# A change to a kernel

A Trainium2 kernel in raw Bass for eight cores. Each change is traced through the code before it is run; then its result is given, and at the end why.

## The inputs

From the reference program:

~~~python
kernel_name = 'mk_adj_preln_d4_adj_r2_cc2d4e'
~~~

The reference program's inputs, by name, type and shape, before any split over the cores:

~~~text
x: float32 [8, 1024, 128]
adj: float32 [8, 1024, 1024]
L0_gnn_eps: float32 [1]
L0_gnn_W1: float32 [128, 256]
L0_gnn_b1: float32 [256]
L0_gnn_W2: float32 [256, 128]
L0_gnn_b2: float32 [128]
L1_gnn_W: float32 [128, 128]
L1_gnn_b: float32 [128]
L2_gnn_W_q: float32 [128, 128]
L2_gnn_W_k: float32 [128, 128]
L2_gnn_W_v: float32 [128, 128]
L2_gnn_W_e: float32 [8, 1]
L2_gnn_W_o: float32 [128, 128]
L3_gnn_W: float32 [4, 128, 128]
L3_gnn_w1: float32 [4, 128]
L3_gnn_b1: float32 [4]
L3_gnn_w2: float32 [4, 128]
L3_gnn_b2: float32 [4]
L3_gnn_alpha: float32 [4]
L3_gnn_bias: float32 [4, 128]
~~~

## The kernel

This version passes the check below. Parts that the changes do not touch are left out, as marked.

~~~python
from contextlib import ExitStack
import numpy as np
import concourse.bass as bass
from concourse import mybir
F32 = mybir.dt.float32
BF16 = mybir.dt.bfloat16
I32 = mybir.dt.int32
ALU = mybir.AluOpType
ACT = mybir.ActivationFunctionType
AX = mybir.AxisListType
P = 128
MASKED = -1.0e30
PENALTY = 1.0e9
LN_EPS = 1e-5
TINY = 1e-20
LEAK = 0.2
def graph_layers(nc, x_in, adj_rows, adj_cols, early_in, late_in, w3_rows_in, out, scratch, shifts, rho_row, sizes):
    _, T, D = x_in.shape
    N = T * P
    C1, H, H3 = sizes["hidden"] // P, sizes["heads"], sizes["gat_heads"]
    HD = D // H
    HALF = 512
    NH = N // HALF
    PARTS = 3
    KS = 6 * HD
    RING = 8
    SCALE = float(HD) ** -0.5
    HT = T // 2
    LN_ACT = T - 2
    WARM = (10, 14, 20, 14, 4, 18, 3)
    assert D == P and NH == 2 and H == 8 and T == 8 and H3 == 4
    uses, count = {}, [0] * 4
    def use(unit, *key):
        uses[key] = (unit, count[unit])
        count[unit] += 1
# ... lines 36 to 48 left out
    DIRECT = 2
    MAX_ORDER = [0, 2, 3, 4, 1, 5, 6, 7]
# ... lines 51 to 56 left out
    FOLDS = 6
# ... lines 58 to 62 left out
    use(3, "pv", 1)
    BLOCKS = [(j, g) for j in range(T) for g in range(2)]
    HG = H // 2
    for j, g in BLOCKS:
        for h in range(HG * g, HG * g + HG):
            use(h % 2, "score", j, h)
    for k in range(NH):
        use(k, "oN", k)
    for k in range(NH):
        use(2 + k, "oT", k)
    for k in range(NH):
        use(k, "wo", k)
    use(2, "hT", 3)
    use(3, "f12")
    use(2, "f2t")
    use(2, "f2b")
    use(2, "ca")
    for t in range(T):
        use((t + 1) % 2, "fts", t)
    use(3, "rho")
    for c in range(T // 2):
        use(3, "base", c)
    for h in range(H3):
        use(h % 2, "acc", h)
    VW = P + 1
    ACC_W = VW + 1
    ACC_PARTS = [(0, 1, 2), (3, 4, 5), (6, 7)]
    with ExitStack() as ctx:
        def sb(name, shape, dt=F32):
            return ctx.enter_context(nc.sbuf_tensor(name, shape, dt))
        def sem(name):
            return ctx.enter_context(nc.semaphore(name))
        U = [ctx.enter_context(nc.psum_tensor(f"U{i}", [P, N], F32)) for i in range(4)]
        fields = {}
        def pack(tensor, widths):
            at = 0
            for name, width in widths.items():
                fields[name] = tensor[:, at:at + width]
                at += width
            assert at == tensor.shape[1]
# ... lines 103 to 111 left out
        bgr, wec, b31c, b32c, alc = (fields[k] for k in ("bg", "we", "b31", "b32", "alpha"))
# ... lines 113 to 127 left out
        val, expo, elu_total = adjN[:, 4, :], adjN[:, 5, :], adjN[:, 6, :]
        adjT = sb("adjT", [P, T, N])
        pm = sb("pm", [P, 2 * 2 * N])
        hb = pm[:, :].rearrange("p (t c) -> p t c", t=T)
# ... lines 132 to 137 left out
        V_END = T * H3 * VW
        vals = s32[:, 0:V_END].rearrange("p (t h d) -> p t h d", t=T, h=H3)
# ... lines 140 to 152 left out
        hT = sb("hT", [P, N])
        tmpT = sb("tmpT", [P, N])
        caT = sb("caT", [P, N])
# ... lines 156 to 158 left out
        RD = len(rd)
# ... lines 160 to 173 left out
        sm3 = sb("sm3", [P, 3, H3])
        f2p, f2x, cb = sm3[:, 0, :], sm3[:, 1, :], sm3[:, 2, :]
        f2top = f2x[0:H3, 0:1]
        r1 = sb("r1", [P, H3, T])
# ... lines 178 to 218 left out
        tile_used = sem("tile_used")
        f2_part = sem("f2_part")
        rho_small = sem("rho_small")
        rho_clipped = sem("rho_clipped")
        rho_out = sem("rho_out")
        rho_in = [sem(f"rho_in{h}") for h in range(H3)]
        decays = sem("decays")
        d_ready = sem("d_ready")
        k_ready = sem("k_ready")
        hb_ready = sem("hb_ready")
        rd_ready = sem("rd_ready")
        mixed = sem("mixed")
        ones_col = sem("ones_col")
        acc_part = sem("acc_part")
        val_ready = sem("val_ready")
        exp_ready = sem("exp_ready")
        elu_done = sem("elu_done")
        block = ctx.enter_context(nc.Block())
        def wait_full(eng, *key):
            u, n = uses[key]
            eng.wait_ge(full[u], n + 1)
            return U[u]
        def wait_free(*key):
            u, n = uses[key]
            nc.tensor.wait_ge(free[u], n + 1)
            return U[u]
        def wait_read(eng, *key):
            u, n = uses[key]
            eng.wait_ge(free[u], n + 2)
        def wait_fold(eng, h, step):
            eng.wait_ge(folded, fold_order.index((h, step)) + 1)
        def apart(eng):
            eng.sem_inc(passed, 1)
        def wait_normalised(eng, i, t):
            if t < LN_ACT:
                eng.wait_ge(h_ready, i * LN_ACT + t + 1)
            else:
                eng.wait_ge(h_rest, i + 1)
        def freed(ins, *key):
            return ins.then_inc(free[uses[key][0]], 1)
        def filled(ins, *key):
            return ins.then_inc(full[uses[key][0]], 1)
        E0 = T * H
        W0 = T * H + T
        def sums_of(h, part):
            u, at = (U[h % 2], (part[0] // 3) * HALF) if part[0] < 6 else (U[2], (h % 2) * HALF)
            return u[:, at:at + len(part) * ACC_W].rearrange("p (t c) -> p t c", c=ACC_W)[:, :, P]
        def acc_of(h, t):
            if t < 6:
                at = (t // 3) * HALF + (t % 3) * ACC_W
                return U[h % 2][:, at:at + VW]
            at = (h % 2) * HALF + (t - 6) * ACC_W
            return U[2][:, at:at + VW]
        @block.sync
        def _(sp):
            for k in range(2):
                c = slice(k * HT, (k + 1) * HT)
                sp.dma_start(xin[:, c, :], x_in[:, c, :]).then_inc(x_loaded[k], 16)
            sp.dma_start(early[:, :], early_in).then_inc(early_loaded, 16)
            for t in range(T):
                sp.dma_start(adjT[:, t, :], adj_cols[t]).then_inc(cols_in[t], 16)
            for t in range(T):
                sp.dma_start(adjN[:, t, :], adj_rows[t]).then_inc(rows_in[t], 16)
            sp.dma_start(late[:, :], late_in).then_inc(late_loaded, 16)
            sp.dma_start(ring[:, 2, :], w3_rows_in).then_inc(w3v_loaded, 16)
            for s in range(2):
                sp.wait_ge(parts_ready, s + 1)
                sp.dma_start(scratch[s].rearrange("k r n -> r k n"), parts[:, s, :, :]).then_inc(parts_out, 16)
            sp.wait_ge(parts_out, 32)
            for s, dst in ((0, qs), (1, ks)):
                src = scratch[s].rearrange("k (h d) n -> k d h n", h=H)
                order = (0, 0, 0, 1, 1, 2) if s == 0 else (0, 1, 2, 0, 1, 0)
                for i, k in enumerate(order):
                    sp.dma_start(dst[i * HD:(i + 1) * HD, :, :], src[k]).then_inc(stacked, 16)
            for c in range(2):
                wait_read(sp, "maxT", c)
                sp.dma_start(shifts[c * 4 * N:(c + 1) * 4 * N].rearrange("(k p) -> k p", p=P), mrow[:, c, :]).then_inc(shift_out, 16)
                sp.wait_ge(shift_out, 16 * c + 16)
                sp.dma_start(qs[KS:KS + 1, 4 * c:4 * c + 4, :].rearrange("a h n -> a (h n)"),
                             shifts[c * 4 * N:(c + 1) * 4 * N].unsqueeze(0)).then_inc(shift_in[c], 16)
            wait_read(sp, "rho")
            sp.dma_start(rho_row.rearrange("(k p) -> k p", p=P), rho_rows).then_inc(rho_out, 16)
            sp.wait_ge(rho_out, 16)
            for h in range(H3):
                sp.dma_start(rho[h], rho_row[h * N:(h + 1) * N].unsqueeze(0).to_broadcast([P, N])).then_inc(rho_in[h], 16)
            for k, part in enumerate(ACC_PARTS):
                c = slice(part[0], part[-1] + 1)
                sp.wait_ge(out_ready, k + 1)
                sp.dma_start(out[:, c, :], elu_total.rearrange("p (t d) -> p t d", t=T)[:, c, :]).then_inc(x_stored, 16)
            sp.wait_ge(x_stored, len(ACC_PARTS) * 16)
        @block.gpsimd
        def _(pool):
            nc.gpsimd.memset(ident[:, :], 0.0).then_inc(setup_pool, 1)
            nc.gpsimd.memset(one, 1.0).then_inc(setup_pool, 1)
            nc.gpsimd.memset(mhalf, -0.5).then_inc(setup_pool, 1)
            nc.gpsimd.memset(minus_one, -1.0).then_inc(setup_pool, 1)
            pool.wait_ge(setup_pool, 4)
            nc.gpsimd.affine_select(out=ident[:, :], in_=ident[:, :], compare_op=ALU.not_equal, fill=1.0,
                                    base=0, pattern=[[-1, P]], channel_multiplier=1).then_inc(setup_pool, 1)
            pool.wait_ge(setup_pool, 5)
            def norm(k, between=None):
                for half in range(2):
                    c = slice(half * HT, half * HT + HT)
                    pool.wait_ge(ln_var, 2 * k + half + 1)
                    nc.gpsimd.tensor_tensor(rstd[:, c], ve[:, c], mhalf[:, c], ALU.pow).then_inc(ln_rstd, 1)
                    if half == 0 and between:
                        between()
            def degree_power(k):
                c = slice(k * HT, (k + 1) * HT)
                pool.wait_ge(deg_ok, k + 1)
                nc.gpsimd.tensor_tensor(dpos[:, c], degc[:, c], mhalf[:, c], ALU.pow).then_inc(deg_power, 1)
# ... lines 330 to 334 left out
            wait_normalised(pool, 0, T - 1)
            nc.gpsimd.tensor_tensor(xin[:, :, :], xin[:, :, :], b2r.unsqueeze(1).to_broadcast([P, T, P]), ALU.add).then_inc(x_based, 1)
            degree_power(0)
            norm(1, between=lambda: degree_power(1))
# ... lines 339 to 347 left out
            for j in range(T):
# ... lines 349 to 352 left out
                apart(pool)
                nc.gpsimd.tensor_scalar(m0[:, :], adjT[:, j, :], 0.0, MASKED, ALU.is_equal, ALU.mult).then_inc(m0_ready, 1)
                pool.wait_ge(m0_ready, j + 1)
                if j >= 2:
# ... lines 357 to 369 left out
            for t in range(T):
                nc.gpsimd.tensor_tensor(hb[:, t, :].rearrange("p (h d) -> p h d", h=H3), b3r,
                                        hN[:, t, :].unsqueeze(1).to_broadcast([P, H3, P]), ALU.add).then_inc(hb_ready, 1)
        @block.scalar
        def _(act):
            def normalise(k, src):
                for t in range(LN_ACT):
                    if t % HT == 0:
                        act.wait_ge(ln_coef, 2 * k + t // HT + 1)
                    nc.scalar.activation(hN[:, t, :], src[:, t, :], ACT.Relu, bias=nm[:, t:t + 1],
                                         scale=rstd[:, t:t + 1]).then_inc(h_ready, 1)
            def to_sbuf(dst, *key):
                u = wait_full(act, *key)
                freed(nc.scalar.activation(dst, u[:, :], ACT.Copy), *key)
            def to_sbuf_halves(dst, *key):
                u = wait_full(act, *key)
                nc.scalar.activation(dst[:, 0:HALF], u[:, 0:HALF], ACT.Copy).then_inc(half_out, 1)
                freed(nc.scalar.activation(dst[:, HALF:N], u[:, HALF:N], ACT.Copy), *key)
            def row_sum(t):
                act.wait_ge(rows_in[t], 16)
                nc.scalar.activation(dump, adjN[:, t, :], ACT.Copy, accum_out=asum[:, t:t + 1]).then_inc(plain_sum, 1)
                act.wait_ge(plain_sum, t + 1)
            def exp_sum(t):
                act.wait_ge(adj_max, t + 1)
                nc.scalar.activation(dump, adjN[:, t, :], ACT.Exp, bias=namax[:, t:t + 1],
                                     accum_out=esum[:, t:t + 1]).then_inc(adj_sum, 1)
                act.wait_ge(adj_sum, t + 1)
            def shift_row(c):
                u = wait_full(act, "maxT", c)
                freed(nc.scalar.activation(mrow[:, c, :], u[0:4 * T, 0:P], ACT.Copy), "maxT", c)
# ... lines 400 to 403 left out
            row_sum(3)
            act.wait_ge(early_loaded, 16)
            for c in range(C1):
                u = wait_full(act, "hid", c)
                freed(nc.scalar.activation(hid[:, c, :], u[:, :], ACT.Relu, bias=b1c[:, c:c + 1]), "hid", c)
            for t in range(HT, T):
# ... lines 410 to 417 left out
            to_sbuf_halves(hT, "hT", 2)
            u = wait_full(act, "q")
            nc.scalar.activation(parts[:, 0, 0, :], u[:, :], ACT.Copy, scale=SCALE)
            freed(nc.scalar.activation(tmpT[:, :], u[:, :], ACT.Copy, scale=SCALE), "q")
            u = wait_full(act, "v")
            freed(nc.scalar.activation(va[:, :, :, 0:HD], u[:, :].rearrange("p (t h d) -> p t h d", t=T, h=H), ACT.Copy), "v")
            for h in range(H):
                if h >= 2:
                    wait_fold(act, h - 2, FOLDS - 1)
                for t in MAX_ORDER:
                    if t >= DIRECT:
# ... lines 429 to 432 left out
            for b, (j, g) in enumerate(BLOCKS):
                for h4 in range(HG):
                    n = b * HG + h4
                    wait_read(act, "score", j, HG * g + h4)
                    nc.scalar.activation(ring[:, n % RING, :], ring[:, n % RING, :], ACT.Exp).then_inc(weights, 1)
            for k in range(NH):
                u = wait_full(act, "pv", 1)
                c = slice(k * HALF, (k + 1) * HALF)
                ins = nc.scalar.activation(hT[:, c], u[:, c], ACT.Copy)
                if k == 0:
                    ins.then_inc(pv_half, 1)
                else:
                    freed(ins, "pv", 1)
            def exp_adj(j):
                act.wait_ge(d_ready, j + 1)
                act.wait_ge(tile_used, E0 + j - RING + 1)
                nc.scalar.activation(ring[:, j, :], adjT[:, j, :], ACT.Exp).then_inc(weights, 1)
            def penalty(j):
                act.wait_ge(weights, E0 + j + 1)
                nc.scalar.activation(adjT[:, j, :], adjT[:, j, :], ACT.Exp, scale=PENALTY).then_inc(k_ready, 1)
            exp_adj(0)
            for k in range(NH):
                u = wait_full(act, "oT", k)
                freed(nc.scalar.activation(hT[:, k * HALF:(k + 1) * HALF], u[:, 0:HALF], ACT.Copy), "oT", k)
            for j in range(1, 4):
# ... lines 458 to 460 left out
            for j in range(4, T):
                exp_adj(j)
            nc.scalar.activation(vals[:, :, :, P], one.unsqueeze(1).to_broadcast([P, T, H3]), ACT.Copy).then_inc(ones_col, 1)
            wait_read(act, "f2b")
            nc.scalar.activation(td[:, :, :], f2m[:, :, :], ACT.Exp)
            nc.scalar.activation(dj[:, :, :], f2m[:, :, :], ACT.Exp, scale=LEAK).then_inc(decays, 1)
            nc.scalar.activation(rhoN[:, :, :].rearrange("p h t -> p t h"), f1x[:, :, :], ACT.Exp, scale=-(1.0 - LEAK)).then_inc(rho_small, 1)
            penalty(0)
            u = wait_full(act, "rho")
            freed(nc.scalar.activation(rho_rows, u[0:H3 * T, 0:P], ACT.Copy), "rho")
            for j in range(1, T):
                penalty(j)
            def scaled_rho(h, j):
                n = h * T + j
                if n >= RD:
                    act.wait_ge(mixed, n - RD + 1)
                else:
                    act.wait_ge(decays, 1)
                if j == 0:
                    act.wait_ge(rho_in[h], 16)
                nc.scalar.activation(rd[n % RD], rho[h], ACT.Copy, scale=dj[:, j, h:h + 1]).then_inc(rd_ready, 1)
            def elu_exp(h):
                act.wait_ge(val_ready, h + 1)
                if h:
                    act.wait_ge(elu_done, h)
                nc.scalar.activation(expo, val, ACT.Exp, bias=minus_one).then_inc(exp_ready, 1)
            for h in range(H3):
                for j in range(T):
                    if h >= 2 and j == 4:
                        elu_exp(h - 2)
                    scaled_rho(h, j)
                    if h == 0 and j == 3:
                        act.wait_ge(tile_used, W0)
                        freed(nc.scalar.activation(caT[:, :], U[2][:, :], ACT.Copy), "ca")
            h = H3 - 1
            elu_exp(h - 1)
            act.wait_ge(elu_done, h)
            for k, part in enumerate(ACC_PARTS):
                c = slice(part[0] * P, (part[-1] + 1) * P)
                act.wait_ge(val_ready, h + 1 + k)
                nc.scalar.activation(expo[:, c], val[:, c], ACT.Exp, bias=minus_one).then_inc(exp_ready, 1)
        @block.tensor
        def _(pe):
            for i in range(4):
                pe.sem_inc(free[i], 1)
            pe.wait_ge(setup_pool, 5)
            def half(ap, i):
                return ap[:, i * HALF:(i + 1) * HALF]
            def halves(u, lhsT, rhs, second=None):
                for i in range(NH):
                    if i and second:
                        second()
                    last = pe.matmul(half(u, i), lhsT, half(rhs, i), start=True, stop=True)
                return last
            def made(*key):
                wait_read(pe, *key)
            def half_made(i):
                pe.wait_ge(half_out, i + 1)
            def aggregate(i, diag):
                u = wait_free("agg", i)
                for m in range(T):
                    if i == 0:
                        pe.wait_ge(cols_in[m], 16)
                    wait_normalised(pe, i, m)
                    for k in range(NH):
                        pe.matmul(half(u, k), hN[:, m, :], half(adjT[:, m, :], k), start=(m == 0), stop=False, skip_group_check=True)
                    last = pe.matmul(u[:, m * P:(m + 1) * P], hN[:, m, :], diag, start=False, stop=(m == T - 1), skip_group_check=True)
                filled(last, "agg", i)
            def features_up(k, *key):
                u = wait_free(*key)
                for t in range(T):
                    if t == HT:
                        keep_clock(WARM[4])
                    wait_normalised(pe, k, t)
                    last = pe.transpose(u[:, t * P:(t + 1) * P], hN[:, t, :], ident[:, :])
                filled(last, *key)
            def keep_clock(count):
                for _ in range(count):
                    pe.matmul(U[3][:, 0:P], ident[:, :], ident[:, :], start=True, stop=True)
            keep_clock(WARM[0])
            pe.wait_ge(setup_dve, 1)
            aggregate(0, identE[:, :])
            half_made(0)
            pe.wait_ge(early_loaded, 16)
            for c in range(C1):
# ... lines 546 to 585 left out
            def turn_shifts(c):
                u = wait_free("maxT", c)
                pe.wait_ge(mneg_ready, c + 1)
                apart(pe)
                filled(pe.transpose(u[0:4 * T, 0:P], mneg[:, 4 * c:4 * c + 4, :].rearrange("p h t -> p (h t)"), ident[:, :]), "maxT", c)
# ... lines 591 to 605 left out
            def attend(b, k):
                j, g = BLOCKS[b]
                pv = U[uses["pv", g][0]]
                if k == 0:
                    pe.wait_ge(weights, (b + 1) * HG)
                for h4 in range(HG):
                    last = pe.matmul(pv[32 * h4:32 * h4 + 32, k * HALF:(k + 1) * HALF], va[:, j, HG * g + h4, :],
                                     half(ring[:, (b * HG + h4) % RING, :], k),
                                     start=(j == 0), stop=(j == T - 1), tile_position=(0, 32 * h4), skip_group_check=True)
                if k == 1:
                    last.then_inc(tile_used, HG)
            pe.wait_ge(stacked, 192)
            pe.wait_ge(ones_row, 1)
            made("v")
            wait_free("pv", 0)
            for b, (j, g) in enumerate(BLOCKS):
                if j == 0:
                    pe.wait_ge(shift_in[g], 16)
                for h4 in range(HG):
# ... lines 625 to 635 left out
                    if b and h4 >= 2:
                        attend(b - 1, h4 - 2)
            pe.wait_ge(tile_used, T * H - HG)
            pe.sem_inc(full[uses["pv", 0][0]], 1)
            attend(len(BLOCKS) - 1, 0)
            attend(len(BLOCKS) - 1, 1)
            pe.wait_ge(tile_used, T * H)
            pe.sem_inc(full[uses["pv", 1][0]], 1)
            for k in range(NH):
# ... lines 645 to 656 left out
                made("oN", k)
                for t in range(HT):
                    last = pe.transpose(u[:, t * P:(t + 1) * P], hN[:, k * HT + t, :], ident[:, :])
                filled(last, "oT", k)
            for k in range(NH):
                u = wait_free("wo", k)
                made("oT", k)
                for t in range(HT):
                    n = k * HT + t
                    last = pe.matmul(u[:, t * P:(t + 1) * P], hT[:, n * P:(n + 1) * P], wT[:, 4, :], start=True, stop=True)
                filled(last, "wo", k)
            keep_clock(WARM[3])
            features_up(3, "hT", 3)
            half_made(3)
            def softmax_adj(j):
                u = wait_free("ca") if j == 0 else U[uses[("ca",)][0]]
                pe.wait_ge(weights, E0 + j + 1)
                for k in range(NH):
                    last = pe.matmul(half(u, k), hN[:, j, :], half(ring[:, j, :], k), start=(j == 0), stop=(j == T - 1),
                                     skip_group_check=True)
                last.then_inc(tile_used, 1)
            def features(t):
                u = wait_free("fts", t)
                filled(pe.matmul(u[:, 0:H3 * P], hT[:, t * P:(t + 1) * P], fields["w3"], start=True, stop=True), "fts", t)
            u = wait_free("f12")
            pe.wait_ge(u12_ready, 1)
            for t in range(T):
                if t == HT:
                    made("hT", 3)
                last = pe.matmul(u[:, t * 2 * H3:(t + 1) * 2 * H3], hT[:, t * P:(t + 1) * P], u12[:, :, :].rearrange("p k h -> p (k h)"),
                                 start=True, stop=True)
            filled(last, "f12")
            features(0)
            u = wait_free("f2t")
            pe.wait_ge(f2_part, 1)
            filled(pe.transpose(u[0:H3, 0:P], f2p, ident[:, :]), "f2t")
            features(1)
            u = wait_free("f2b")
            filled(pe.matmul(u[:, 0:H3], f2top.to_broadcast([H3, P]), ident[0:H3, 0:H3], start=True, stop=True), "f2b")
            for t in range(2, 4):
                softmax_adj(t - 2)
                features(t)
            u = wait_free("rho")
            pe.wait_ge(rho_clipped, 1)
            filled(pe.transpose(u[0:H3 * T, 0:P], rhoN[:, :, :].rearrange("p h t -> p (h t)"), ident[:, :]), "rho")
            for t in range(4, T):
                features(t)
                softmax_adj(t - 2)
            softmax_adj(T - 2)
            softmax_adj(T - 1)
            def base(c):
                u = wait_free("base", c)
                made("ca")
                pe.wait_ge(w3a_ready, 1)
                for i in range(2):
                    t = 2 * c + i
                    last = pe.matmul(half(u, i), caT[:, t * P:(t + 1) * P], w3a, start=True, stop=True)
                filled(last, "base", c)
            def weigh(h, j, t):
                return pe.matmul(acc_of(h, t), ring[:, j, t * P:(t + 1) * P], vals[:, j, h, :],
                                 start=(j == 0 and t in (0, 3, 6)), stop=(j == T - 1), skip_group_check=True)
            LAST_J = 5
            pe.wait_ge(ones_col, 1)
            for h in range(H3):
                wait_free("acc", h)
                for j in range(LAST_J if h == H3 - 1 else T):
                    pe.wait_ge(mixed, h * T + j + 1)
                    for t in range(T):
                        if j == 0 and t == 6:
                            if h < 2:
                                made("ca")
                            else:
                                pe.wait_ge(val_ready, h - 1)
                        last = weigh(h, j, t)
                    last.then_inc(tile_used, 1)
                    if h == 0 and j >= 4:
                        base(j - 4)
            pe.wait_ge(mixed, H3 * T)
            for part in ACC_PARTS:
                for j in range(LAST_J, T):
                    for t in part:
                        last = weigh(H3 - 1, j, t)
                last.then_inc(acc_part, 1)
        @block.vector
        def _(dve):
            V = nc.vector
            steps = [0]
            def own(ins):
                steps[0] += 1
                ins.then_inc(own_dve, 1)
                dve.wait_ge(own_dve, steps[0])
            def own_freed(ins, *key):
                freed(ins, *key)
                wait_read(dve, *key)
            def layer_norm(i, src, ready=None, with_degree=False):
                def coefficients(k):
                    c = slice(k * HT, k * HT + HT)
                    dve.wait_ge(ln_rstd, 2 * i + k + 1)
                    if with_degree:
                        dve.wait_ge(deg_power, k + 1)
                        own(V.tensor_tensor(dinv[:, c], deg[:, c], dpos[:, c], ALU.mult))
                        own(V.tensor_tensor(rstd[:, c], rstd[:, c], dinv[:, c], ALU.mult))
                    V.scalar_tensor_tensor(nm[:, c], mv[:, c, 0], -1.0, rstd[:, c], ALU.mult, ALU.mult).then_inc(ln_coef, 1)
                for k in range(2):
                    if ready:
                        ready(k)
                    if k:
                        coefficients(k - 1)
                    for t in range(k * HT, k * HT + HT):
                        last = V.bn_stats(st[:, t, :], src[:, t, :])
                    own(last)
                    apart(dve)
                    for t in range(k * HT, k * HT + HT):
                        last = V.bn_aggr(mv[:, t, :], st[:, t, :])
                    own(last)
                    c = slice(k * HT, k * HT + HT)
                    V.tensor_scalar(ve[:, c], mv[:, c, 1], LN_EPS, None, ALU.add).then_inc(ln_var, 1)
                coefficients(1)
                dve.wait_ge(ln_coef, 2 * i + 2)
                for t in range(LN_ACT, T):
                    ins = V.tensor_scalar(hN[:, t, :], src[:, t, :], rstd[:, t:t + 1], nm[:, t:t + 1], ALU.mult, ALU.add)
                own(ins)
                V.tensor_scalar(hN[:, LN_ACT:T, :], hN[:, LN_ACT:T, :], 0.0, None, ALU.max).then_inc(h_rest, 1)
            def half_nodes(u):
                return u[:, 0:HALF].rearrange("p (t d) -> p t d", t=HT)
            def set_diagonal(k):
                dve.wait_ge(x_loaded[k], 16)
                if k:
                    dve.wait_ge(early_loaded, 16)
                    dve.wait_ge(setup_pool, 5)
                    own(V.tensor_scalar(oneE, epsc, 1.0, None, ALU.add))
                    V.tensor_scalar(identE[:, :], ident[:, :], oneE, None, ALU.mult).then_inc(setup_dve, 1)
            layer_norm(0, xin, ready=set_diagonal)
            own(V.tensor_copy(identB[:, :], ident[:, :]))
            own(V.tensor_reduce(headm[:, :], ident[:, :].rearrange("p (h d) -> p h d", h=H), AX.X, ALU.add))
            def degrees(k):
                c = slice(k * HT, (k + 1) * HT)
                dve.wait_ge(plain_sum, (k + 1) * HT)
                own(V.tensor_scalar(deg[:, c], asum[:, c], 1.0, None, ALU.add))
                V.tensor_scalar(degc[:, c], deg[:, c], 1e-30, None, ALU.max).then_inc(deg_ok, 1)
                own(V.tensor_scalar(deg[:, c], deg[:, c], 0.0, None, ALU.is_gt))
            for t in range(T):
                dve.wait_ge(rows_in[t], 16)
                own(V.tensor_reduce(amax[:, t:t + 1], adjN[:, t, :], AX.X, ALU.max))
                V.tensor_scalar(namax[:, t:t + 1], amax[:, t:t + 1], -1.0, None, ALU.mult).then_inc(adj_max, 1)
                if t == T - 3:
                    degrees(0)
            def add_mlp(k):
                u = wait_full(dve, "mlp", k)
                c = slice(k * HT, (k + 1) * HT)
                own_freed(V.tensor_tensor(x[:, c, :], xin[:, c, :], half_nodes(u), ALU.add), "mlp", k)
                if k:
                    degrees(1)
# ... lines 810 to 833 left out
            def add_lin1(k):
                c = slice(k * HT, (k + 1) * HT)
                u = wait_full(dve, "lin1", k)
                for t in range(HT):
                    n = k * HT + t
                    ins = V.scalar_tensor_tensor(hN[:, n, :], u[:, t * P:(t + 1) * P], dinv[:, n:n + 1], bgr, ALU.mult, ALU.add)
                own_freed(ins, "lin1", k)
                own(V.scalar_tensor_tensor(x[:, c, :], hN[:, c, :], 0.0, x[:, c, :], ALU.max, ALU.add))
# ... lines 842 to 845 left out
            def head_keys(*heads):
                for h in heads:
                    V.tensor_scalar(kh[h], parts[:, 1, 0, :], headm[:, h:h + 1], None, ALU.mult).then_inc(k_head, 1)
# ... lines 849 to 851 left out
            def fold(h, step):
# ... lines 853 to 861 left out
                else:
                    ins = V.tensor_tensor(f[:, :, 0:width], f[:, :, 0:width], f[:, :, width:2 * width], ALU.max)
                ins.then_inc(folded, 1)
            def direct_max(h, t):
                u = wait_full(dve, "max", h, t)
                apart(dve)
                freed(V.tensor_tensor_reduce(u[:, :], u[:, :], maskN[t], 1.0, 3.0 * MASKED, ALU.add, ALU.max,
                                             mx[:, h, t:t + 1]), "max", h, t)
            def shifts_of(c):
                wait_fold(dve, 4 * c + 3, FOLDS - 1)
                wait_read(dve, "max", 4 * c + 3, DIRECT - 1)
                g = slice(4 * c, 4 * c + 4)
                own(V.tensor_tensor(mneg[:, g, :], wpos[:, g].unsqueeze(2).to_broadcast([P, 4, T]),
                                    amax.unsqueeze(1).to_broadcast([P, 4, T]), ALU.mult))
                own(V.tensor_tensor(mneg[:, g, :], mneg[:, g, :], mx[:, g, :], ALU.add))
                V.tensor_scalar(mneg[:, g, :], mneg[:, g, :], -1.0, None, ALU.mult).then_inc(mneg_ready, 1)
            for h in range(H):
                direct_max(h, 0)
# ... lines 880 to 899 left out
            def pm_done(j):
                wait_read(dve, "score", j, H - 2)
                wait_read(dve, "score", j, H - 1)
                dve.sem_inc(pm_used, 1)
            for b, (j, g) in enumerate(BLOCKS):
                dve.wait_ge(pm_ready, j + 1)
                for h in range(HG * g, HG * g + HG):
                    n = b * HG + h % HG
                    u = wait_full(dve, "score", j, h)
                    if n >= RING:
                        dve.wait_ge(tile_used, n - RING + 1)
                    ins = V.scalar_tensor_tensor(ring[:, n % RING, :], pm[:, bass.ds(sign[h] + (j % 2) * 2 * N, N)],
                                                 wabs[:, h:h + 1], u[:, :], ALU.mult, ALU.add)
# ... lines 913 to 917 left out
            freed(V.tensor_copy(tmpT[:, :], u[:, :]), "pv", 0)
            V.tensor_tensor(w3a.rearrange("p (h n) -> p h n", h=H3), w3, oma.unsqueeze(2).to_broadcast([P, H3, P]), ALU.mult).then_inc(w3a_ready, 1)
            for k in range(NH):
                u = wait_full(dve, "oN", k)
                o4 = u[:, :].rearrange("p (g t h d) -> p g t h d", g=2, t=HT, h=4)
                own(V.reciprocal(rden[:, :, :, :], o4[:, :, :, :, HD]))
                for g in range(2):
                    ins = V.tensor_tensor(hN[:, k * HT:(k + 1) * HT, g * 4 * HD:(g + 1) * 4 * HD].rearrange("p t (h d) -> p t h d", h=4),
                                          o4[:, g, :, :, 0:HD], rden[:, g, :, :].unsqueeze(3).to_broadcast([P, HT, 4, HD]), ALU.mult)
                own_freed(ins, "oN", k)
            def add_wo(k):
                u = wait_full(dve, "wo", k)
                c = slice(k * HT, (k + 1) * HT)
                own_freed(V.tensor_tensor(x[:, c, :], x[:, c, :], half_nodes(u), ALU.add), "wo", k)
            layer_norm(3, x, ready=add_wo)
            def features(t):
                u = wait_full(dve, "fts", t)
                freed(V.tensor_copy(vals[:, t, :, 0:P], u[:, 0:H3 * P].rearrange("p (h d) -> p h d", h=H3)), "fts", t)
            u = wait_full(dve, "f12")
            f12 = u[:, 0:T * 2 * H3].rearrange("p (t k h) -> p t k h", t=T, k=2)
            own(V.tensor_tensor(f2m[:, :, :], f12[:, :, 1, :], b32c.unsqueeze(1).to_broadcast([P, T, H3]), ALU.add))
            V.tensor_reduce(f2p, f2m[:, :, :].rearrange("p t h -> p h t"), AX.X, ALU.max).then_inc(f2_part, 1)
            features(0)
            u = wait_full(dve, "f2t")
            freed(V.tensor_reduce(f2top, u[0:H3, 0:P], AX.X, ALU.max), "f2t")
            features(1)
            u = wait_full(dve, "f2b")
            top = u[:, 0:H3]
            own(V.tensor_tensor(cb, b31c, top, ALU.add))
            own_freed(V.tensor_tensor(f1x[:, :, :], f12[:, :, 0, :], cb.unsqueeze(1).to_broadcast([P, T, H3]), ALU.add), "f12")
            own_freed(V.tensor_tensor(f2m[:, :, :], f2m[:, :, :], top.unsqueeze(1).to_broadcast([P, T, H3]), ALU.subtract), "f2b")
            features(2)
            dve.wait_ge(rho_small, 1)
            V.tensor_scalar(rhoN[:, :, :], rhoN[:, :, :], 1.0, None, ALU.min).then_inc(rho_clipped, 1)
            for t in range(3, T):
                features(t)
            own(V.tensor_scalar(x[:, :, :], x[:, :, :], 1.0, None, ALU.subtract))
            def base(c):
                u = wait_full(dve, "base", c)
                dve.wait_ge(hb_ready, 2 * c + 2)
                for i in range(2):
                    t = 2 * c + i
                    ins = V.scalar_tensor_tensor(hb[:, t, :], u[:, i * HALF:(i + 1) * HALF], re[:, t:t + 1], hb[:, t, :], ALU.mult, ALU.add)
                freed(ins, "base", c)
            x_of = x[:, :, :].rearrange("p t d -> p (t d)")
            def normalise_part(h, part):
                t0, n = part[0], len(part)
                own(V.reciprocal(r1[:, h, t0:t0 + n], sums_of(h, part)))
                own(V.tensor_scalar(r1[:, h, t0:t0 + n], r1[:, h, t0:t0 + n], alc[:, h:h + 1], None, ALU.mult))
                for t in part:
                    ins = V.scalar_tensor_tensor(val[:, t * P:(t + 1) * P], acc_of(h, t)[:, 0:P], r1[:, h, t:t + 1],
                                                 hb[:, t, h * P:(h + 1) * P], ALU.mult, ALU.add)
                return ins
            def elu(h):
                dve.wait_ge(exp_ready, h + 1)
                own(V.scalar_tensor_tensor(expo, expo, 1.0, val, ALU.min, ALU.max))
                V.scalar_tensor_tensor(x_of, expo, 1.0 / H3, x_of, ALU.mult, ALU.add).then_inc(elu_done, 1)
            for h in range(H3):
                for j in range(T):
                    n = h * T + j
                    if h == 0:
                        dve.wait_ge(k_ready, j + 1)
                    dve.wait_ge(rd_ready, n + 1)
                    dve.wait_ge(tile_used, W0 + n - RING + 1)
                    V.scalar_tensor_tensor(ring[:, j, :], rd[n % RD], td[:, j, h:h + 1], adjT[:, j, :],
                                           ALU.max, ALU.mult).then_inc(mixed, 1)
                    if h == 1 and j >= 4:
                        base(j - 4)
                    if h >= 2 and j == 3:
                        elu(h - 2)
                if h:
                    dve.wait_ge(tile_used, W0 + h * T)
                    normalise_part(h - 1, ACC_PARTS[0])
                    freed(normalise_part(h - 1, ACC_PARTS[1]), "acc", h - 1)
                    normalise_part(h - 1, ACC_PARTS[2]).then_inc(val_ready, 1)
            h = H3 - 1
            elu(h - 1)
            dve.wait_ge(elu_done, h)
            for k, part in enumerate(ACC_PARTS):
                dve.wait_ge(acc_part, k + 1)
                normalise_part(h, part).then_inc(val_ready, 1)
                c = slice(part[0] * P, (part[-1] + 1) * P)
                dve.wait_ge(exp_ready, h + 1 + k)
                own(V.scalar_tensor_tensor(expo[:, c], expo[:, c], 1.0, val[:, c], ALU.min, ALU.max))
                V.scalar_tensor_tensor(elu_total[:, c], expo[:, c], 1.0 / H3, x_of[:, c], ALU.mult, ALU.add).then_inc(out_ready, 1)
def kernel(**inputs):
    import numpy as _np
    import concourse.bacc as _bacc
    from concourse import mybir as _mybir
    from concourse.bass_utils import run_bass_kernel_spmd as _run
    a = {name: _np.asarray(value) for name, value in inputs.items()}
    graphs, nodes, width = a["x"].shape
    tiles = nodes // P
    def by_rows(w):
        return w.reshape(-1, P, w.shape[-1]).transpose(1, 0, 2).reshape(P, -1)
    def same(v):
        return _np.broadcast_to(v.reshape(1, -1), (P, v.size))
    early = {"w1": a["L0_gnn_W1"], "w2": by_rows(a["L0_gnn_W2"]), "b1": a["L0_gnn_b1"].reshape(-1, P).T,
             "b2": same(a["L0_gnn_b2"]), "eps": same(a["L0_gnn_eps"])}
    squares = [a[n] for n in ("L1_gnn_W", "L2_gnn_W_q", "L2_gnn_W_k", "L2_gnn_W_v", "L2_gnn_W_o")]
    late = {"wT": _np.concatenate([w.T for w in squares], axis=1), "w3": by_rows(a["L3_gnn_W"].reshape(-1, width)),
            "b3": same(a["L3_gnn_bias"]), "bg": same(a["L1_gnn_b"]), "we": same(a["L2_gnn_W_e"]),
            "b31": same(a["L3_gnn_b1"]), "b32": same(a["L3_gnn_b2"]), "alpha": same(a["L3_gnn_alpha"])}
    shared = {
        "early": _np.ascontiguousarray(_np.concatenate(list(early.values()), axis=1)),
        "late": _np.ascontiguousarray(_np.concatenate(list(late.values()), axis=1)),
        "w3_rows": _np.ascontiguousarray(_np.concatenate([same(a["L3_gnn_w1"]), same(a["L3_gnn_w2"])], axis=1)),
    }
    sizes = {"hidden": a["L0_gnn_W1"].shape[1], "heads": a["L2_gnn_W_e"].shape[0], "gat_heads": a["L3_gnn_W"].shape[0],
             "early": {k: v.shape[1] for k, v in early.items()}, "late": {k: v.shape[1] for k, v in late.items()}}
    per_graph = []
    for g in range(graphs):
        per_graph.append({
            "x_tiles": _np.ascontiguousarray(a["x"][g].reshape(tiles, P, width).transpose(1, 0, 2)),
            "adj_rows": _np.ascontiguousarray(a["adj"][g].reshape(tiles, P, nodes)),
            "adj_cols": _np.ascontiguousarray(a["adj"][g].T.reshape(tiles, P, nodes)),
            **shared})
    nc = _bacc.Bacc("TRN2", target_bir_lowering=False, num_devices=1)
    given = {name: nc.dram_tensor(name, v.shape, _mybir.dt.from_np(v.dtype), kind="ExternalInput").ap() for name, v in per_graph[0].items()}
    out = nc.dram_tensor("out_x", (P, tiles, width), _mybir.dt.float32, kind="ExternalOutput").ap()
    scratch = nc.dram_tensor("scratch_qk_parts", (2, 3, width, nodes), _mybir.dt.bfloat16, kind="Internal").ap()
    shifts = nc.dram_tensor("scratch_shifts", (sizes["heads"] * nodes,), _mybir.dt.bfloat16, kind="Internal").ap()
    rho_row = nc.dram_tensor("scratch_rho", (sizes["gat_heads"] * nodes,), _mybir.dt.float32, kind="Internal").ap()
    graph_layers(nc, given["x_tiles"], given["adj_rows"], given["adj_cols"], given["early"], given["late"], given["w3_rows"],
                 out, scratch, shifts, rho_row, sizes)
    r = _run(nc, per_graph, core_ids=list(range(graphs)))
    return _np.stack([r.results[g]["out_x"].transpose(1, 0, 2).reshape(nodes, width) for g in range(graphs)])
~~~

## The check

Each version is built for the chip and then run in the instruction-level simulator with its race detector on. The run must end, and the outputs must be finite and agree with the reference within bounds. A version can fail by a data race, a semaphore race, a deadlock, NaN or inf, wrong values, a read of memory that it has not written, or a refusal by the build. The simulator fills memory that was never written with NaN and refuses most reads of bytes that still belong to an earlier tile.

## Change 1, to the kernel above

~~~diff
--- before.py
+++ after.py
@@ -72,16 +72,18 @@
         use(2 + k, "oT", k)
     for k in range(NH):
         use(k, "wo", k)
-    use(2, "hT", 3)
+    use(0, "hT", 3)
+    use(2, "ca")
     use(3, "f12")
-    use(2, "f2t")
-    use(2, "f2b")
-    use(2, "ca")
-    for t in range(T):
+    use(1, "fts", 0)
+    use(0, "fts", 1)
+    use(1, "f2t")
+    use(0, "f2b")
+    for t in range(2, T):
         use((t + 1) % 2, "fts", t)
     use(3, "rho")
     for c in range(T // 2):
-        use(3, "base", c)
+        use(3 - 2 * (c % 2), "base", c)
     for h in range(H3):
         use(h % 2, "acc", h)
     VW = P + 1
@@ -230,6 +232,8 @@
         mixed = sem("mixed")
         ones_col = sem("ones_col")
         acc_part = sem("acc_part")
+        sums_ready = sem("sums_ready")
+        scaled = sem("scaled")
         val_ready = sem("val_ready")
         exp_ready = sem("exp_ready")
         elu_done = sem("elu_done")
@@ -300,6 +304,8 @@
             sp.dma_start(rho_row.rearrange("(k p) -> k p", p=P), rho_rows).then_inc(rho_out, 16)
             sp.wait_ge(rho_out, 16)
             for h in range(H3):
+                if h == 1:
+                    sp.wait_ge(rho_in[0], 16)
                 sp.dma_start(rho[h], rho_row[h * N:(h + 1) * N].unsqueeze(0).to_broadcast([P, N])).then_inc(rho_in[h], 16)
             for k, part in enumerate(ACC_PARTS):
                 c = slice(part[0], part[-1] + 1)
@@ -484,14 +490,24 @@
                 if h:
                     act.wait_ge(elu_done, h)
                 nc.scalar.activation(expo, val, ACT.Exp, bias=minus_one).then_inc(exp_ready, 1)
+            def scaled_sums(h):
+                act.wait_ge(sums_ready, h + 1)
+                if h:
+                    act.wait_ge(elu_done, h)
+                for t in range(T):
+                    ins = nc.scalar.activation(val[:, t * P:(t + 1) * P], acc_of(h, t)[:, 0:P], ACT.Copy, scale=r1[:, h, t:t + 1])
+                    if t == 5:
+                        freed(ins, "acc", h)
+                ins.then_inc(scaled, 1)
+            act.wait_ge(tile_used, W0)
+            freed(nc.scalar.activation(caT[:, :], U[2][:, :], ACT.Copy), "ca")
             for h in range(H3):
                 for j in range(T):
                     if h >= 2 and j == 4:
                         elu_exp(h - 2)
                     scaled_rho(h, j)
-                    if h == 0 and j == 3:
-                        act.wait_ge(tile_used, W0)
-                        freed(nc.scalar.activation(caT[:, :], U[2][:, :], ACT.Copy), "ca")
+                if h:
+                    scaled_sums(h - 1)
             h = H3 - 1
             elu_exp(h - 1)
             act.wait_ge(elu_done, h)
@@ -526,11 +542,11 @@
                         pe.matmul(half(u, k), hN[:, m, :], half(adjT[:, m, :], k), start=(m == 0), stop=False, skip_group_check=True)
                     last = pe.matmul(u[:, m * P:(m + 1) * P], hN[:, m, :], diag, start=False, stop=(m == T - 1), skip_group_check=True)
                 filled(last, "agg", i)
-            def features_up(k, *key):
+            def features_up(k, *key, between=lambda: keep_clock(WARM[4])):
                 u = wait_free(*key)
                 for t in range(T):
                     if t == HT:
-                        keep_clock(WARM[4])
+                        between()
                     wait_normalised(pe, k, t)
                     last = pe.transpose(u[:, t * P:(t + 1) * P], hN[:, t, :], ident[:, :])
                 filled(last, *key)
@@ -666,8 +682,6 @@
                     last = pe.matmul(u[:, t * P:(t + 1) * P], hT[:, n * P:(n + 1) * P], wT[:, 4, :], start=True, stop=True)
                 filled(last, "wo", k)
             keep_clock(WARM[3])
-            features_up(3, "hT", 3)
-            half_made(3)
             def softmax_adj(j):
                 u = wait_free("ca") if j == 0 else U[uses[("ca",)][0]]
                 pe.wait_ge(weights, E0 + j + 1)
@@ -678,6 +692,9 @@
             def features(t):
                 u = wait_free("fts", t)
                 filled(pe.matmul(u[:, 0:H3 * P], hT[:, t * P:(t + 1) * P], fields["w3"], start=True, stop=True), "fts", t)
+            features_up(3, "hT", 3, between=lambda: softmax_adj(0))
+            softmax_adj(1)
+            half_made(3)
             u = wait_free("f12")
             pe.wait_ge(u12_ready, 1)
             for t in range(T):
@@ -687,23 +704,25 @@
                                  start=True, stop=True)
             filled(last, "f12")
             features(0)
+            features(1)
             u = wait_free("f2t")
             pe.wait_ge(f2_part, 1)
             filled(pe.transpose(u[0:H3, 0:P], f2p, ident[:, :]), "f2t")
-            features(1)
+            softmax_adj(2)
             u = wait_free("f2b")
+            made("f2t")
             filled(pe.matmul(u[:, 0:H3], f2top.to_broadcast([H3, P]), ident[0:H3, 0:H3], start=True, stop=True), "f2b")
-            for t in range(2, 4):
-                softmax_adj(t - 2)
-                features(t)
+            features(2)
+            softmax_adj(3)
             u = wait_free("rho")
             pe.wait_ge(rho_clipped, 1)
             filled(pe.transpose(u[0:H3 * T, 0:P], rhoN[:, :, :].rearrange("p h t -> p (h t)"), ident[:, :]), "rho")
-            for t in range(4, T):
+            for j in range(4, T):
+                softmax_adj(j)
+                if j < 6:
+                    features(j - 1)
+            for t in range(5, T):
                 features(t)
-                softmax_adj(t - 2)
-            softmax_adj(T - 2)
-            softmax_adj(T - 1)
             def base(c):
                 u = wait_free("base", c)
                 made("ca")
@@ -717,6 +736,8 @@
                                  start=(j == 0 and t in (0, 3, 6)), stop=(j == T - 1), skip_group_check=True)
             LAST_J = 5
             pe.wait_ge(ones_col, 1)
+            for c in range(T // 2):
+                base(c)
             for h in range(H3):
                 wait_free("acc", h)
                 for j in range(LAST_J if h == H3 - 1 else T):
@@ -726,11 +747,9 @@
                             if h < 2:
                                 made("ca")
                             else:
-                                pe.wait_ge(val_ready, h - 1)
+                                pe.wait_ge(scaled, h - 1)
                         last = weigh(h, j, t)
                     last.then_inc(tile_used, 1)
-                    if h == 0 and j >= 4:
-                        base(j - 4)
             pe.wait_ge(mixed, H3 * T)
             for part in ACC_PARTS:
                 for j in range(LAST_J, T):
@@ -932,24 +951,24 @@
             layer_norm(3, x, ready=add_wo)
             def features(t):
                 u = wait_full(dve, "fts", t)
-                freed(V.tensor_copy(vals[:, t, :, 0:P], u[:, 0:H3 * P].rearrange("p (h d) -> p h d", h=H3)), "fts", t)
+                freed(V.tensor_tensor(vals[:, t, :, 0:P], u[:, 0:H3 * P].rearrange("p (h d) -> p h d", h=H3),
+                                      alc.unsqueeze(2).to_broadcast([P, H3, P]), ALU.mult), "fts", t)
             u = wait_full(dve, "f12")
             f12 = u[:, 0:T * 2 * H3].rearrange("p (t k h) -> p t k h", t=T, k=2)
             own(V.tensor_tensor(f2m[:, :, :], f12[:, :, 1, :], b32c.unsqueeze(1).to_broadcast([P, T, H3]), ALU.add))
             V.tensor_reduce(f2p, f2m[:, :, :].rearrange("p t h -> p h t"), AX.X, ALU.max).then_inc(f2_part, 1)
             features(0)
+            features(1)
             u = wait_full(dve, "f2t")
             freed(V.tensor_reduce(f2top, u[0:H3, 0:P], AX.X, ALU.max), "f2t")
-            features(1)
             u = wait_full(dve, "f2b")
             top = u[:, 0:H3]
             own(V.tensor_tensor(cb, b31c, top, ALU.add))
             own_freed(V.tensor_tensor(f1x[:, :, :], f12[:, :, 0, :], cb.unsqueeze(1).to_broadcast([P, T, H3]), ALU.add), "f12")
             own_freed(V.tensor_tensor(f2m[:, :, :], f2m[:, :, :], top.unsqueeze(1).to_broadcast([P, T, H3]), ALU.subtract), "f2b")
-            features(2)
             dve.wait_ge(rho_small, 1)
             V.tensor_scalar(rhoN[:, :, :], rhoN[:, :, :], 1.0, None, ALU.min).then_inc(rho_clipped, 1)
-            for t in range(3, T):
+            for t in range(2, T):
                 features(t)
             own(V.tensor_scalar(x[:, :, :], x[:, :, :], 1.0, None, ALU.subtract))
             def base(c):
@@ -960,14 +979,19 @@
                     ins = V.scalar_tensor_tensor(hb[:, t, :], u[:, i * HALF:(i + 1) * HALF], re[:, t:t + 1], hb[:, t, :], ALU.mult, ALU.add)
                 freed(ins, "base", c)
             x_of = x[:, :, :].rearrange("p t d -> p (t d)")
+            def invert(h, part):
+                t0, n = part[0], len(part)
+                return V.reciprocal(r1[:, h, t0:t0 + n], sums_of(h, part))
             def normalise_part(h, part):
-                t0, n = part[0], len(part)
-                own(V.reciprocal(r1[:, h, t0:t0 + n], sums_of(h, part)))
-                own(V.tensor_scalar(r1[:, h, t0:t0 + n], r1[:, h, t0:t0 + n], alc[:, h:h + 1], None, ALU.mult))
+                own(invert(h, part))
                 for t in part:
                     ins = V.scalar_tensor_tensor(val[:, t * P:(t + 1) * P], acc_of(h, t)[:, 0:P], r1[:, h, t:t + 1],
                                                  hb[:, t, h * P:(h + 1) * P], ALU.mult, ALU.add)
                 return ins
+            def add_rest(h):
+                dve.wait_ge(scaled, h + 1)
+                V.tensor_tensor(val.rearrange("p (t d) -> p t d", t=T), val.rearrange("p (t d) -> p t d", t=T),
+                                hb[:, :, h * P:(h + 1) * P], ALU.add).then_inc(val_ready, 1)
             def elu(h):
                 dve.wait_ge(exp_ready, h + 1)
                 own(V.scalar_tensor_tensor(expo, expo, 1.0, val, ALU.min, ALU.max))
@@ -981,25 +1005,32 @@
                     dve.wait_ge(tile_used, W0 + n - RING + 1)
                     V.scalar_tensor_tensor(ring[:, j, :], rd[n % RD], td[:, j, h:h + 1], adjT[:, j, :],
                                            ALU.max, ALU.mult).then_inc(mixed, 1)
-                    if h == 1 and j >= 4:
-                        base(j - 4)
-                    if h >= 2 and j == 3:
+                    if h == 0 and 1 <= j <= 4:
+                        base(j - 1)
+                    if h >= 2 and j == 2:
+                        add_rest(h - 2)
+                    if h >= 2 and j == 5:
                         elu(h - 2)
                 if h:
                     dve.wait_ge(tile_used, W0 + h * T)
-                    normalise_part(h - 1, ACC_PARTS[0])
-                    freed(normalise_part(h - 1, ACC_PARTS[1]), "acc", h - 1)
-                    normalise_part(h - 1, ACC_PARTS[2]).then_inc(val_ready, 1)
+                    for part in ACC_PARTS:
+                        ins = invert(h - 1, part)
+                    ins.then_inc(sums_ready, 1)
             h = H3 - 1
+            add_rest(h - 1)
             elu(h - 1)
             dve.wait_ge(elu_done, h)
-            for k, part in enumerate(ACC_PARTS):
-                dve.wait_ge(acc_part, k + 1)
-                normalise_part(h, part).then_inc(val_ready, 1)
+            def finish(k, part):
                 c = slice(part[0] * P, (part[-1] + 1) * P)
                 dve.wait_ge(exp_ready, h + 1 + k)
                 own(V.scalar_tensor_tensor(expo[:, c], expo[:, c], 1.0, val[:, c], ALU.min, ALU.max))
                 V.scalar_tensor_tensor(elu_total[:, c], expo[:, c], 1.0 / H3, x_of[:, c], ALU.mult, ALU.add).then_inc(out_ready, 1)
+            for k, part in enumerate(ACC_PARTS):
+                dve.wait_ge(acc_part, k + 1)
+                normalise_part(h, part).then_inc(val_ready, 1)
+                if k:
+                    finish(k - 1, ACC_PARTS[k - 1])
+            finish(k, part)
 def kernel(**inputs):
     import numpy as _np
     import concourse.bacc as _bacc
~~~

### Trace

1. The diff in order.
 - Use table: "hT",3 moves to U0, "ca" becomes U2's next use, f2t moves to U1, f2b to U0, and base alternates U3/U1.
 - New semaphores `sums_ready` and `scaled`.
 - SP waits for `rho_in[0]` before the second rho load.
 - ACT: the caT copy moves ahead of the head loop, and `scaled_sums` writes val from PSUM.
 - PE: softmax_adj(0) and (1) move into and after features_up(3). features, f2t, f2b and rho are reordered. All four bases run before the heads, and `scaled` replaces `val_ready` at t == 6.
 - DVE: alpha is folded into vals, base moves to h == 0, and `invert`, `add_rest` and `finish` are new.

2. Do the per-unit counts match the program order? From "wo" on, the table gives these sequences:
 - U0: wo0, hT3, fts1, f2b, fts3, fts5, fts7, acc0, acc2.
 - U1: wo1, fts0, f2t, fts2, fts4, fts6, base1, base3, acc1, acc3.
 - U2: oT0, ca.
 - U3: oT1, f12, rho, base0, base2.
 PE issues hT3, f12, fts0, fts1, f2t, f2b, fts2, rho, fts3, fts4, fts5, fts6, fts7, base0 to base3, then the heads. Each unit's subsequence agrees. "ca" never increments `full`, but it is U2's last use, so no later `full` wait is shifted.

3. Can PE stall inside features_up(3)? `between=lambda: softmax_adj(0)` waits `free[2]` for oT0, which ACT frees, and weights 65 from `exp_adj(0)`. hN tile 0 was already waited for by the loop. softmax_adj(1) needs weights 66. `exp_adj(j)` waits tile_used 57+j, which is 64 at j = 7, and attention alone supplies 64. `exp_adj(0)` and `exp_adj(1)` do not depend on the moved PE work. The default argument still calls `keep_clock` for the other features_up calls.

4. f2t and f2b now sit on different units. Is f2top still ordered? Previously the shared unit's wait covered it. Now `made("f2t")` waits `free[1]` to n+2, which comes from DVE's reduce into f2top. PE's f2t needs fts0 freed, and DVE's `features(0)` precedes its f2t read. f2b needs fts1 freed, and DVE's `features(1)` also precedes it. No cycle.

5. rho: PE waits `free[3]` after f12 and `rho_clipped`. DVE frees f12 in the f1x write, then frees f2b; ACT waits f2b, writes rhoN and increments `rho_small`; DVE clips. PE had already issued f2b. features(2) needs only U1 after f2t. The chain ends.

6. caT: ACT waits tile_used 72 before any scaled_rho. softmax_adj(7) needs weights 72, from `exp_adj(7)`, already behind ACT. The features interleaved there need DVE copies, which do not wait on scaled_rho. The wait is reachable.

7. Does moving features(5..7) behind softmax_adj(7) expose hT? tile_used 72 no longer implies that those hT reads are done. That would matter only if a rd slot lay over hT; the rd list is left out. In the old order scaled_rho(0,0..3) already ran without that wait, so slots 0 to 3 cannot have relied on it. Slots from 4 on cannot be settled on the printed lines.

8. The bases before the heads: base0 waits for rho freed, base1 for fts6. base2 waits for DVE's base(0), which follows mixed n = 1; base3 waits for base(1), after n = 2. DVE's mixed n waits tile_used 65+n, at most 72 for head 0, and rd_ready from ACT. No weigh is needed, so no deadlock. `hb_ready` 2c+2 is still waited for, and Pool writes hb without a printed dependence on heads. acc1 waits base3 freed.

9. Alpha: vals is scaled per head by `alc`, while column P stays one. The sums stay unscaled, and acc/sum carries alpha once. The alpha multiply of r1 is gone from `normalise_part`, so head 3 agrees too. The new tensor_tensor has one PSUM input and one broadcast SBUF input, within the PSUM limit in the Trainium skill. The features were already filled after "late" had been needed.

10. `invert` for three parts increments only on the last. The Trainium skill's PSUM page gives VectorE as strict FIFO, and the last increment follows the two earlier reciprocals; the passing code relies on this in `own(last)` after bn_stats. ACT then reads r1 for all t. Scale as a [P,1] operand on a Copy is legal.

11. PSUM collisions among the heads. At scaled_sums(0), ACT reads U0 and U2 bank 0; PE is on head 1 in U1 and U2 bank 1; DVE has finished its inverts. Head 2 waits acc0 freed (t == 5, after all U0 reads) before U0, and `scaled` ≥ 1 before U2 bank 0. Head 3 waits acc1 freed and `scaled` ≥ 2. Head 3's tail uses U1 and U2 bank 1, while scaled_sums(2) reads U0 and U2 bank 0. No bank meets two engines.

12. The val chain by hand:
 - Head 2: DVE j = 2 add_rest(0), with scaled 1 posted before scaled_rho(2,0); val_ready 1. ACT j = 4 elu_exp(0), exp_ready 1; DVE j = 5 elu(0), elu_done 1. DVE's j = 3 needs ACT's j = 3, issued before elu_exp; DVE's j = 4 and 5 follow exp.
 - scaled_sums(1) waits sums_ready 2 and elu_done 1, so val is no longer read.
 - Head 3 repeats with 2. After it: sums_ready 3, scaled 3, add_rest(2), val_ready 3, elu_exp(2), exp_ready 3, elu(2), elu_done 3.
 - The tail gives val_ready 4, 5, 6 and exp_ready 4, 5, 6. finish(0) follows normalise 1, finish(1) follows normalise 2, then finish(2). Columns are disjoint.

13. Is hb visible to add_rest on the same engine? DVE's base3 increment reaches PE's acc1 wait, then tile_used for head 1, which DVE awaits at n = 16, before add_rest(0). x between elus is ordered through elu_done, ACT and `scaled`. The first write of val by ACT follows sums_ready, so it comes after DVE's old adjN reads.

14. SP's extra wait only delays loads; `rho_in[0]` reaches 16 unaided.

15. Weighing: counts, banks and the val handshake all close. The riskiest new access is ACT's read of acc banks beside PE's next head, closed by `pe.wait_ge(scaled, h - 1)` and the acc free. The left-out rd list leaves a small residue. The forecast is that the version passes.

Verdict before the run: it passes the check (chance of passing: 82 in 100).

### Result

The version passed the check. It also gave the right result on a Trainium2 chip.

## Why change 1 passed

A near version failed with a data race:

~~~text
RaceCondition: Single-core race (core 0)
READ(sm3) without proper synchronization with prior op WRITE(sm3) which is DVE instruction #330, but this READ is only synchronized with DVE instructions through #329.
Prior Instruction I-2960 : DVE TensorReduce wait:S[full1]>=57 out=[dt.float32@sm3_set+4:[[12, 4], [1, 1]]] in=[dt.float32@U1_set:[[1024, 4], [1, 128]]] op=AluOpType.max axis=AxisListType.X  update:S[free1]++1
[cut]
~~~

From that version to this one:

~~~diff
--- before.py
+++ after.py
@@ -711,4 +711,5 @@
             softmax_adj(2)
             u = wait_free("f2b")
+            made("f2t")
             filled(pe.matmul(u[:, 0:H3], f2top.to_broadcast([H3, P]), ident[0:H3, 0:H3], start=True, stop=True), "f2b")
             features(2)
~~~

The place most easily broken is the f2b matmul, which reads `f2top` in sm3 after DVE's max has written it. Before the change, "f2t" and "f2b" were consecutive uses of one PSUM unit, so `wait_free("f2b")` waited for the release made by DVE's reduce and ordered the read as well.

The change puts them on different units: `use(1, "f2t")` and `use(0, "f2b")`. In the new table the use before "f2b" on U0 is fts 1, so `wait_free("f2b")` now waits only for DVE's `features(1)`. DVE issues the write of `f2top` directly after that multiply into `vals`.

The added `made("f2t")` waits on `free[1]` for the count which that reduce itself posts. This restores the order.

The near version differs only in lacking `made("f2t")`. Its message names the writer, a DVE TensorReduce into sm3 that waits on full1 and updates free1. It says the READ is synchronized through #329 while the write is #330, exactly one instruction short, as the unit of fts 1 predicts. The reader's line is cut, but the f2b matmul is the only read of `f2top` in the printed code, and the one added line stands directly before it.

The rule comes from the code and the message: a PSUM release does not order a buffer that its engine writes only after the instruction that posts it. The reported chip run of the passing version was also right; no chip run of the near version is reported.

The trace in hindsight. Step 4 decided the case: it saw that the shared unit's wait used to cover `f2top`, found that f2b now "needs fts1 freed", and closed the gap with `made("f2t")`, which is the one line the near version lacks.

Step 7 rested on the left-out rd list; the simulator run reports no race there, and the slots' addresses stay unprinted. The counts of steps 3, 6, 8 and 12 recompute: tile_used 57+j gives 64 at j = 7, W0 is 72, 65+n gives 72 at n = 7, and the tail's val_ready is 4, 5, 6.

To carry over. When PSUM uses that shared a unit are moved to separate units, list every SBUF value the old shared wait also ordered, and check that the new wait's count, or that of another wait before the read, is posted by the instruction that writes that value, by a later compute instruction of the same engine, or by an instruction already ordered after the write by a wait or a drain, not by one issued before it.
